# A change to a kernel

A Trainium2 kernel in raw Bass. Each change is traced through the code before it is run; then its result is given, and at the end why.

## The inputs

From the reference program:

~~~python
kernel_name = 'mk_adaln_d2_jaxref_r8_021c7c'
~~~

The reference program's inputs, by name, type and shape:

~~~text
L0_attn_x: float32 [4, 256, 512]
L0_attn_wq: float32 [512, 512]
L0_attn_wk: float32 [512, 128]
L0_attn_wv: float32 [512, 128]
L0_attn_wo: float32 [512, 512]
L0_ffn_gate_w: float32 [16, 512]
L0_ffn_w_gate_up: float32 [16, 256, 512]
L0_ffn_w_down: float32 [16, 512, 128]
L0_ffn_shared_w_gate_up: float32 [1024, 512]
L0_ffn_shared_w_down: float32 [512, 512]
L0_c: float32 [4, 512]
L0_wmod: float32 [512, 3072]
L1_attn_Wq: float32 [4096, 512]
L1_attn_bq: float32 [4096]
L1_attn_Wk: float32 [1024, 512]
L1_attn_bk: float32 [1024]
L1_attn_Wv: float32 [1024, 512]
L1_attn_bv: float32 [1024]
L1_attn_Wo: float32 [512, 4096]
L1_attn_M: float32 [8, 128, 128]
L1_attn_z: float32 [8, 128]
L1_ffn_gate_w: float32 [1376, 512]
L1_ffn_up_w: float32 [1376, 512]
L1_ffn_down_w: float32 [512, 1376]
L1_ffn_gate_scale: float32 []
L1_ffn_up_scale: float32 []
L1_ffn_down_scale: float32 []
L1_c: float32 [4, 512]
L1_wmod: float32 [512, 3072]
~~~

## The kernel

This version passes the check below. Parts that the changes do not touch are left out, as marked.

~~~python
from contextlib import ExitStack
import numpy as np
import concourse.bass as bass
from concourse import mybir
FP = mybir.dt.float32
FR = mybir.dt.float32r
BF = mybir.dt.bfloat16
U32 = mybir.dt.uint32
ALU = mybir.AluOpType
ACT = mybir.ActivationFunctionType
AX = mybir.AxisListType
P = 128
D = 512
KC = D // P
B, S = 4, 256
T = B * S
HALF = T // 2
# ... lines 18 to 26 left out
H1 = 8
G1 = 4
FF = 1376
FFN_W = KC * 2 * P + D
UP_W = KC * 2 * P
MZ = KC * P
MZ_W = P + 2
HEAD_W = KC * P + MZ_W + G1 * D
# ... lines 35 to 41 left out
FFN0, HEADS, FFN1 = range(3)
N_STEPS = {FFN0: SHARED + E, HEADS: H1, FFN1: (FF + P - 1) // P}
SEGMENTS = []
_at = 0
for _kind in (FFN0, HEADS, FFN1):
# ... lines 47 to 49 left out
HEAD0 = 2 * N_STEPS[FFN0]
LAST_STEP = _at - 1
UNITS = 2 * NKV
TURN_Q1 = 1
# ... lines 54 to 67 stand in the diff
    with ctx:
        def sem(name):
            return ctx.enter_context(nc.semaphore(name))
        def sb(name, shape, dt=FP, where=ctx):
            return where.enter_context(nc.sbuf_tensor(name, shape, dt))
        x = sb("x", [P, T // P, D])
        act_hi = sb("act_hi", [P, KC, T], FR)
        act_lo = sb("act_lo", [P, KC, T], FR)
        wmod = sb("wmod", [P, 2, KC, D])
        xn = sb("xn", [P, TH, D])
        h32 = sb("h32", [P, 2, KC, S])
        ident = sb("ident", [P, P])
# ... lines 80 to 85 left out
        mod_row = sb("mod_row", [B, 2, D])
        gate_row = sb("gate_row", [B, 2, D])
        row_of = sb("row_of", [B, B, P])
        modc = sb("modc", [P, 2, MOD_CH * KC, B])
        sign = sb("sign", [B, D])
# ... lines 91 to 99 left out
        bq = sb("bq", [P, H1])
# ... lines 101 to 124 left out
        probsT = sb("probsT", [P, 2, 2, REP * P], FP, early)
        early.close()
        w_in = sb("w_in", [P, 2, HEAD_W])
        w_hi = sb("w_hi", [P, 2, FFN_W], FR)
        w_lo = sb("w_lo", [P, 2, FFN_W], FR)
        silu = sb("silu", [P, 2, HALF])
        inner = sb("inner", [P, 2, HALF])
        inner_hi = sb("inner_hi", [P, 2, HALF], FR)
        inner_lo = sb("inner_lo", [P, 2, HALF], FR)
        share = sb("share", [P, 2, HALF])
        below = sb("below", [P, HALF])
        sig = sb("sig", [P, HALF])
        sig_hi = sb("sig_hi", [P, HALF], FR)
        sig_lo = sb("sig_lo", [P, HALF], FR)
# ... lines 139 to 152 left out
        gate1b = sb("gate1b", [P, B, D])
        gates = sb("gates", [P, 2, B, D])
        heads_out = xn[:, 2:4, :]
        sums = h32[0:VW, 1].rearrange("v k s -> v (k s)").rearrange("v (r q) -> v r q", r=2)
        ps = ctx.enter_context(nc.psum_tensor("ps", [P, 8, 512], FP))
        x_in = [sem(f"x_in{h}") for h in range(2)]
        small_in = sem("small_in")
        late_in = sem("late_in")
# ... lines 161 to 167 stand in the diff
        out_stored = sem("out_stored")
        const_zero = sem("const_zero")
        const_ready = sem("const_ready")
# ... lines 171 to 187 left out
        h32_done = sem("h32_done")
# ... lines 189 to 215 left out
        addend_done = sem("addend_done")
        resid_done = sem("resid_done")
# ... lines 218 to 227 left out
        group_pair = sem("group_pair")
        group_sum = sem("group_sum")
        up_hi = sem("up_hi")
        up_lo = sem("up_lo")
        down_hi = sem("down_hi")
        down_lo = sem("down_lo")
        up_done = sem("up_done")
        down_done = sem("down_done")
# ... lines 236 to 238 left out
        inner_hi_done = sem("inner_hi_done")
        inner_lo_done = sem("inner_lo_done")
        q1_done = sem("q1_done")
        below_done = sem("below_done")
        above_done = sem("above_done")
        elu_done = sem("elu_done")
        sig_done = sem("sig_done")
        sig_hi_done = sem("sig_hi_done")
        sig_lo_done = sem("sig_lo_done")
        den_done = sem("den_done")
        rden_done = sem("rden_done")
        ret_done = sem("ret_done")
        ret_turned = sem("ret_turned")
        block = ctx.enter_context(nc.Block())
        def cols_count(l, q):
            return 4 * l + (0, 1, None, 2, 3)[q]
        def mod_used(at):
# ... lines 256 to 261 stand in the diff
            return next(k for k, _, base, n in SEGMENTS if base <= a < base + n)
        def ffn_count(a):
            return a if a < HEAD0 else a - 2 * H1
        def chunk_of(a, i):
            kind, _, base, _ = next(s for s in SEGMENTS if s[2] <= a < s[2] + s[3])
            return kind, a - base + 2 * i
        @block.sync
        def _(sp):
            for l in range(2):
                sp.dma_start(cond[:, l], d["cond"][l]).then_inc(small_in, 16)
            sp.dma_start(wmod[:, 0], d["wmod"][0, 0]).then_inc(wmod_in[0], 16)
            sp.dma_start(x[:, 0:TH], d["x"][:, 0:TH]).then_inc(x_in[0], 16)
            sp.dma_start(wmod[:, 1], d["wmod"][0, 1]).then_inc(wmod_in[1], 16)
            sp.dma_start(wqkv_in[:], d["wqkv"]).then_inc(wqkv_arrived, 16)
            sp.dma_start(x[:, TH:2 * TH], d["x"][:, TH:2 * TH]).then_inc(x_in[1], 16)
            for j in range(2, 4):
                sp.wait_ge(mod_mm, j - 1)
                sp.dma_start(wmod[:, j % 2], d["wmod"][0, j]).then_inc(wmod_in[j % 2], 16)
            sp.dma_start(wo_in[:], d["wo"]).then_inc(wo_arrived, 16)
            sp.dma_start(gw[:], d["gate_w"]).then_inc(late_in, 16)
            sp.dma_start(bq[:], d["bq"]).then_inc(late_in, 16)
            sp.dma_start(scales[:], d["scales"].to_broadcast([P, 3])).then_inc(late_in, 16)
            sp.wait_ge(ones_ready, 1)
            sp.dma_start(d["comb"][0:SHARED, :].rearrange("s (r t) -> s r t", t=P),
                         ones_row[:].unsqueeze(1).to_broadcast([SHARED, T // P, P])).then_inc(ones_stored, 16)
            for j in range(4, 2 * MOD_CH):
                sp.wait_ge(mod_mm, j - 1)
                sp.dma_start(wmod[:, j % 2], d["wmod"][j // MOD_CH, j % MOD_CH]).then_inc(wmod_in[j % 2], 16)
# ... lines 290 to 300 stand in the diff
                sp.wait_ge(resid_done, 7 + h)
                sp.dma_start(d["out"][:, h * TH:(h + 1) * TH], x[:, h * TH:(h + 1) * TH]).then_inc(out_stored, 16)
            sp.wait_ge(out_stored, 32)
        @block.gpsimd
        def _(pool):
            g = nc.gpsimd
            g.memset(ident[:], 0.0).then_inc(const_zero, 1)
# ... lines 308 to 312 left out
            g.iota(iota_e[:], pattern=[[1, E]], base=0, channel_multiplier=0,
                   allow_small_or_imprecise_dtypes=True).then_inc(const_zero, 1)
            pool.wait_ge(const_zero, 6)
            g.affine_select(out=ident[:], in_=ident[:], compare_op=ALU.not_equal, fill=1.0,
                            base=0, pattern=[[-1, P]], channel_multiplier=1).then_inc(const_ready, 1)
            g.affine_select(out=causal[:], in_=causal[:], compare_op=ALU.is_ge, fill=NEG,
                            base=0, pattern=[[-1, P]], channel_multiplier=1).then_inc(const_ready, 1)
            g.affine_select(out=row_of[:], in_=row_of[:], compare_op=ALU.not_equal, fill=1.0,
                            base=0, pattern=[[-1, B], [0, P]], channel_multiplier=1).then_inc(const_ready, 1)
            def ln_root(n):
                h = slice(n * TH, (n + 1) * TH)
                var, root = (mv0[:, h, 1], rstd0[:, h]) if n < 2 else (mv[:, :, 1], rstd[:])
                pool.wait_ge(ln_stats, n + 1)
                g.tensor_scalar(var_eps[:], var, EPS, 1.0, ALU.add, ALU.mult).then_inc(ln_eps, 1)
                pool.wait_ge(ln_eps, n + 1)
                g.tensor_tensor(root, var_eps[:], minus_half[:], ALU.pow).then_inc(ln_rstd, 1)
            def rest_of_batch(c):
                pool.wait_ge(act_hi_done, c + 1)
                g.tensor_tensor(xa_lo[:], h32[:, 0], xa_hi[:].bitcast(FP), ALU.subtract).then_inc(act_lo_done, 1)
            def rest_of_act(m):
                b = m % B
                pool.wait_ge(act_hi_done, m + 1)
# ... lines 335 to 358 stand in the diff
            ln_root(0)
            ln_root(1)
            rest_of_batch(0)
            with pool.Fori(0, B - 1) as b:
                rest_of_batch(b + 1)
            ln_root(2)
# ... lines 365 to 380 stand in the diff
            act.wait_ge(small_in, 2 * 16)
            a_.activation(silu_c[:], cond[:], ACT.Silu).then_inc(silu_c_done, 1)
            def take_row(at):
# ... lines 384 to 387 left out
                a_.activation(mod_row[:, at % 2], ps[0:B, MOD_BANK[at], :], ACT.Copy).then_inc(row_ev, 1)
            def split_act(m):
                b = m % B
                act.wait_ge(h32_done, m + 1)
                a_.activation(act_hi[:, :, b * S:(b + 1) * S], h32[:, m % 2], ACT.Copy).then_inc(act_hi_done, 1)
            def split_batch(c):
                act.wait_ge(h32_done, c + 1)
                a_.activation(xa_hi[:], h32[:, 0], ACT.Copy).then_inc(act_hi_done, 1)
            def split_qkv(c, j):
                act.wait_ge(qkv_mm, 2 * c + (j + 1))
                a_.activation(q_parts[:, j, :, 0::2, :], ps[:, 4, :].rearrange("p (h e) -> p h e", e=HD)
                              .unsqueeze(2).to_broadcast([P, NH, 2, HD]), ACT.Copy)
                k = ps[:, 5, 0:P].rearrange("p (g e) -> p g e", e=HD)
                a_.activation(k_parts[:, j, :, 0:2, :], k.unsqueeze(2).to_broadcast([P, NKV, 2, HD]),
                              ACT.Copy).then_inc(qkv_hi_done, 1)
            def take_q(c, iblk):
                act.wait_ge(q_turned, 4 * c + (2 * iblk + 1))
                a_.activation(q_stack[:, iblk, 0:PAIRS // 2, :], ps[:, 4:6, :], ACT.Copy).then_inc(q_ev, 1)
            def take_k(c):
                act.wait_ge(k_turned, c + 1)
                a_.activation(k_stack[:, 0:2, :].rearrange("p g t -> p (g t)"), ps[:, 4, :], ACT.Copy).then_inc(k_ev, 1)
# ... lines 409 to 411 left out
            a_.activation(wqkv_hi[:], wqkv_in[:], ACT.Copy).then_inc(wqkv_hi_done, 1)
# ... lines 413 to 418 left out
            a_.activation(wo_hi[:], wo_in[:], ACT.Copy).then_inc(wqkv_hi_done, 1)
# ... lines 420 to 425 left out
            a_.activation(gw_parts[:, :, 0:E], gw[:], ACT.Copy).then_inc(gw_split, 1)
            take_row(5)
            def attend(b, more):
                def take_sums(n):
# ... lines 430 to 432 left out
                    a_.activation(sums[:, n % 2], ps[0:VW, 6, :], ACT.Copy).then_inc(sums_ev, 1)
# ... lines 434 to 455 left out
                a_.activation(act_hi[:, :, b * S:(b + 1) * S] if isinstance(b, int) else act_hi[:, :, bass.ts(b, S)],
                              ps[:, 4:6, :].rearrange("p c (m s) -> p (c m) s", s=S),
                              ACT.Copy).then_inc(heads_hi, 1)
# ... lines 459 to 461 left out
            def take_logits(h):
                act.wait_ge(logits_mm, h + 1)
                a_.activation(logitsT[:], ps[0:2 * E, ROUTE_BANK[h], :], ACT.Copy).then_inc(logits_ev, 1)
            def soften(h):
                act.wait_ge(gap_done, h + 1)
                a_.activation(e2[:], gap[:], ACT.Exp).then_inc(e2_done, 1)
            def store_shares(h):
# ... lines 469 to 471 left out
                a_.activation(combT[:], ps[0:E, SHARES_BANK[h], :], ACT.Copy).then_inc(comb_ev, 1)
                act.wait_ge(comb_ev, h + 1)
                act.dma_start(d["comb"][SHARED:SHARED + E, h * HALF:(h + 1) * HALF], combT[:]).then_inc(comb_stored, 16)
            def gate_rows(c):
                dst = gate1b[:] if c == 3 else gates[:, c % 2]
                act.wait_ge(gate_mm, c + 1)
                if c == 2:
                    act.wait_ge(resid_done, 2)
                a_.activation(dst, ps[:, 0:4, :], ACT.Copy).then_inc(gate_ev, 1)
            gate_rows(0)
            split_act(4)
            split_act(5)
# ... lines 484 to 490 left out
            take_row(MOD_CH + 5)
            gate_rows(3)
            store_shares(0)
# ... lines 494 to 500 stand in the diff
            def split_down(a, i):
                kind, r = kind_of(a), a % 2
# ... lines 503 to 508 stand in the diff
            def split_inner(a, i):
                if a >= 2:
                    act.wait_ge(down_done, a - 1 + 2 * i)
                a_.activation(inner_hi[:, a % 2], inner[:, a % 2], ACT.Copy).then_inc(inner_hi_done, 1)
            def ffn_step(a, i, half, layer0):
                r = a % 2
                if layer0:
                    c = a - half * N_STEPS[FFN0] + 2 * i
                    if a >= 2:
                        act.wait_ge(inner_done, a - 1 + 2 * i)
                    act.dma_start(share[:, r], d["comb"][bass.ds(c, 1), half * HALF:(half + 1) * HALF]
# ... lines 520 to 523 left out
                    act.wait_ge(inner_done, k - 1 + 2 * i)
                gate_scale = one[:, 0:1] if layer0 else scales[:, 0:1]
# ... lines 526 to 551 stand in the diff
            for seg, (kind, half, base, n) in enumerate(SEGMENTS):
# ... lines 553 to 568 stand in the diff
                    if seg == 0 and s == n - 1:
# ... lines 570 to 576 stand in the diff
            links = [0]
            def link(ins):
# ... lines 579 to 582 left out
            v.tensor_copy(ident_r[:], ident[:])
            v.tensor_copy(ident_bf[:], ident[:])
            v.tensor_copy(causal_bf[:], causal[:]).then_inc(const_bf, 1)
            def mod_columns(l, q):
                dve.wait_ge(mod_turned, cols_count(l, q) + 1)
                v.tensor_scalar(modc[:, l, q * KC:(q + 1) * KC, :],
                                ps[:, MOD_BANK[MOD_CH * l + q], 0:KC * B].rearrange("p (m b) -> p m b", b=B),
                                1.0 if q in (1, 4) else 0.0, None, ALU.add).then_inc(mod_cols, 1)
            def make_gate(l, w):
# ... lines 592 to 597 left out
                gate = gate_row[:, w]
                link(v.scalar_tensor_tensor(gate, sign[:], -1.0, row, ALU.add, ALU.mult))
# ... lines 600 to 606 stand in the diff
                for j, t in enumerate(tiles):
                    v.bn_stats(stats[:, j, :], x[:, t, :]).then_inc(ln_tmp, 1)
                dve.wait_ge(ln_tmp, TH * (n + 1))
                for j, t in enumerate(tiles):
# ... lines 611 to 620 stand in the diff
            def norm_batch(c):
                for j in range(2):
                    t = bass.ds(2 * c + j, 1)
                    ins = v.tensor_scalar(xn[:, j:j + 1, :], x[:, t, :], mv0[:, t, 0], rstd0[:, t],
                                          ALU.subtract, ALU.mult)
                ins.then_inc(xn0_done, 1)
            def modulate_batch(c):
                dve.wait_ge(turned, c + 1)
                dve.wait_ge(act_lo_done, c)
                for k in range(KC):
                    src = ps[:, 4 + k // 2, (k % 2) * S:(k % 2 + 1) * S]
                    ins = v.tensor_scalar(h32[:, 0, k, :], src, modc[:, 0, KC + k, bass.ds(c, 1)],
                                          modc[:, 0, k, bass.ds(c, 1)], ALU.mult, ALU.add)
                ins.then_inc(h32_done, 1)
            def rest_of_qkv(c, j):
                dve.wait_ge(qkv_hi_done, 2 * c + (j + 1))
                q = ps[:, 4, :].rearrange("p (h e) -> p h e", e=HD)
                v.tensor_tensor(q_parts[:, j, :, 1::2, :], q.unsqueeze(2).to_broadcast([P, NH, 2, HD]),
                                q_parts[:, j, :, 0::2, :].bitcast(FP), ALU.subtract)
                k = ps[:, 5, 0:P].rearrange("p (g e) -> p g e", e=HD)
                v.tensor_tensor(k_parts[:, j, :, 2:4, :], k.unsqueeze(2).to_broadcast([P, NKV, 2, HD]),
                                k_parts[:, j, :, 0:2, :].bitcast(FP), ALU.subtract)
# ... lines 643 to 653 left out
            def modulate(m, banks):
                ln, b = m // B, m % B
                l, q = ln // 2, 3 * (ln % 2)
                dve.wait_ge(turned, m + 1)
# ... lines 658 to 664 stand in the diff
            def residual(seq, gate, down_scale, bank):
                for j, t in enumerate(half_tiles(seq % 2)):
# ... lines 667 to 678 stand in the diff
            dve.wait_ge(ln_rstd, 1)
            norm_batch(0)
# ... lines 681 to 687 stand in the diff
            dve.wait_ge(wqkv_hi_done, 2)
            v.tensor_tensor(wo_lo[:], wo_in[:], wo_hi[:].bitcast(FP), ALU.subtract).then_inc(wqkv_lo_done, 1)
# ... lines 690 to 698 left out
            v.tensor_tensor(gw_parts[:, :, E:2 * E], gw[:], gw_parts[:, :, 0:E].bitcast(FP), ALU.subtract).then_inc(gw_split, 1)
            dve.wait_ge(ln_rstd, 2)
            def attend(b, more):
# ... lines 702 to 710 left out
                for n in range(UNITS):
# ... lines 712 to 719 left out
                    v.tensor_tensor(shifted[:, r, :, 0:w].rearrange("p (c h) s -> p c h s", c=2), sc,
                                    row_max[:, r, :].rearrange("p (c h) -> p c h", c=2).unsqueeze(3)
                                    .to_broadcast([P, 2, 2, w]), ALU.subtract).then_inc(shift_done, 1)
# ... lines 723 to 741 left out
                lo = act_lo[:, :, b * S:(b + 1) * S] if isinstance(b, int) else act_lo[:, :, bass.ts(b, S)]
                hi = act_hi[:, :, b * S:(b + 1) * S] if isinstance(b, int) else act_hi[:, :, bass.ts(b, S)]
                v.tensor_tensor(lo, ps[:, 4:6, :].rearrange("p c (m s) -> p (c m) s", s=S),
                                hi.bitcast(FP), ALU.subtract).then_inc(heads_taken, 1)
# ... lines 746 to 748 left out
            def route(h):
# ... lines 750 to 752 left out
                v.tensor_tensor(logits[:], logits[:], parts[:, :, 1, :], ALU.add).then_inc(logits_done, 1)
# ... lines 754 to 757 left out
                v.tensor_tensor(gap[:], top8[:, :, 1], top8[:, :, 0], ALU.subtract).then_inc(gap_done, 1)
                link(v.tensor_copy(top_f[:], top_at[:, :, 0:2]))
                dve.wait_ge(e2_done, h + 1)
                link(v.tensor_scalar(w2[:], e2[:], 1.0, None, ALU.add))
# ... lines 762 to 766 left out
                link(ins)
                v.tensor_tensor(pick1[:], pick1[:], pick2[:], ALU.add).then_inc(comb_done, 1)
# ... lines 769 to 779 stand in the diff
            make_gate(1, 0)
            route(0)
# ... lines 782 to 784 left out
            def rest_of_inner(a, i):
                dve.wait_ge(inner_hi_done, a + 1 + 2 * i)
                if a >= 2:
                    dve.wait_ge(down_done, a - 1 + 2 * i)
            def ffn_step(a, i, layer0):
# ... lines 790 to 792 left out
                dst = inner[:, r]
                ins = v.scalar_tensor_tensor(dst, ps[:, 2 * r + 1, :], up_scale, silu[:, r], ALU.mult, ALU.mult)
                if layer0:
# ... lines 796 to 798 left out
                    ins = v.tensor_tensor(dst, inner[:, r], share[:, r], ALU.mult)
                ins.then_inc(inner_done, 1)
                rest_of_inner(a, i)
                v.tensor_tensor(inner_lo[:, r], inner[:, r], inner_hi[:, r].bitcast(FP),
# ... lines 803 to 827 stand in the diff
                    ins = v.tensor_scalar(den[:, c, :], nd[c][:, :, P], DEN_EPS, None, ALU.add)
                ins.then_inc(den_done, 1)
                dve.wait_ge(den_done, k + 1 + 2 * i)
                v.reciprocal(rden[:], den[:]).then_inc(rden_done, 1)
                dve.wait_ge(rden_done, k + 1 + 2 * i)
                for c in range(2):
# ... lines 834 to 857 stand in the diff
            def three(out, w, xs, first, last):
                t_.matmul(out, w[0], xs[0], start=first, stop=False)
                t_.matmul(out, w[0], xs[1], start=False, stop=False)
                return t_.matmul(out, w[1], xs[0], start=False, stop=last)
            def modulation(at):
                pe.wait_ge(wmod_in[at % 2], 16 * (at // 2 + 1))
                for k in range(KC):
                    ins = t_.matmul(ps[0:B, MOD_BANK[at], :], silu_c[:, at // MOD_CH, k, :], wmod[:, at % 2, k, :],
                                    start=k == 0, stop=k == KC - 1)
                ins.then_inc(mod_mm, 1)
            def turn_row(at):
                pe.wait_ge(row_ev, at + 1)
                for m in range(KC):
                    c = m * B
                    ins = t_.transpose(ps[:, MOD_BANK[at], c:c + B], mod_row[:, at % 2, m * P:(m + 1) * P],
                                       ident[0:B, 0:B])
                ins.then_inc(mod_turned, 1)
            def gate_rows(c):
                pe.wait_ge(gate_row_done, c + 1)
                if c >= 1:
                    pe.wait_ge(gate_ev, c)
# ... lines 879 to 889 stand in the diff
                pe.wait_ge(xn0_done, c + 1)
                for k in range(KC):
                    for j in range(2):
                        at = (k % 2) * S + j * P
                        ins = t_.transpose(ps[:, 4 + k // 2, at:at + P], xn[:, j, k * P:(k + 1) * P], ident[:])
                ins.then_inc(turned, 1)
            def project(c, j):
                pe.wait_ge(act_lo_done, c + 1)
                if j == 0:
                    pe.wait_ge(h32_done, c + 1)
                else:
                    pe.wait_ge(qkv_lo_done, 2 * c + 1)
                for bank, cols in ((4, slice(0, D)), (5, slice(D, QKV))):
                    for k in range(KC):
                        ins = three(ps[:, bank, 0:cols.stop - cols.start],
# ... lines 905 to 907 left out
            def stack_q(c, iblk, part):
                if part == 0 and iblk == 0:
                    pe.wait_ge(qkv_lo_done, 2 * c + 2)
                elif part == 0:
# ... lines 912 to 915 left out
                for a in range(PAIRS // 2):
                    h = 2 * (part * PAIRS // 2 + a)
                    both = q_parts[:, iblk, h:h + 2, :, :].rearrange("p h a e -> p (h a e)")
                    ins = t_.matmul(ps[:, 4 + a // 4, (a % 4) * P:(a % 4 + 1) * P], both, ident_r[:],
# ... lines 920 to 951 left out
            def attend(b, more):
# ... lines 953 to 1026 left out
                def turn_heads(iblk):
                    for k in range(KC):
                        c = (k % 2) * S + iblk * P
                        ins = t_.transpose(ps[:, 4 + k // 2, c:c + P], heads_out[:, iblk, k * P:(k + 1) * P], ident[:])
# ... lines 1031 to 1045 left out
            for half in range(2):
                if half == 1:
                    pe.wait_ge(gate_ev, 1)
                for j in range(TH):
                    t = half * TH + j
                    for k in range(KC):
                        ins = three(ps[:, 4 * (1 - half) + j, :],
                                    (act_hi[:, k, t * P:(t + 1) * P], act_lo[:, k, t * P:(t + 1) * P]),
                                    (wo_hi[:, k, :], wo_lo[:, k, :]), k == 0, k == KC - 1)
# ... lines 1055 to 1061 stand in the diff
                if at == 2:
                    turn_row(MOD_CH)
                    turn_row(MOD_CH + 1)
            pe.wait_ge(addend_done, 2)
            gate_rows(1)
            def route(h, bank):
                pe.wait_ge(act_lo_done, 6 + 2 * h)
                cols = slice(h * HALF, (h + 1) * HALF)
                for k in range(KC):
                    for q, xa in enumerate((act_hi, act_lo)):
                        ins = t_.matmul(ps[0:2 * E, bank, :], gw_parts[:, k, :], xa[:, k, cols],
# ... lines 1073 to 1075 left out
                for j in range(TH):
                    ins = t_.transpose(ps[:, bank, 2 * j * E:2 * (j + 1) * E], logitsT[:, j * P:(j + 1) * P],
                                       ident[0:2 * E, 0:2 * E])
                ins.then_inc(logits_turned, 1)
            def turn_shares(h, bank):
                pe.wait_ge(comb_done, h + 1)
                for j in range(TH):
                    ins = t_.transpose(ps[0:E, bank, j * P:(j + 1) * P], pick1[:, j, :], ident[:])
# ... lines 1084 to 1097 left out
            pe.wait_ge(comb_ev, 1)
            def down(a, i, s, seg):
                r = a % 2
# ... lines 1101 to 1107 stand in the diff
                                (w_hi[:, r, UP_W:UP_W + D], w_lo[:, r, UP_W:UP_W + D]), s == 0, last)
                ins.then_inc(down_done, 1)
            def xs_of(half):
                cols = slice(half * HALF, (half + 1) * HALF)
                return lambda k: (act_hi[:, k, cols], act_lo[:, k, cols])
            def ffn_step(a, i, s, seg, half):
                r, xs = a % 2, xs_of(half)
                pe.wait_ge(up_lo, a + 1 + 2 * i)
                if a >= 2:
                    pe.wait_ge(inner_done_of(a - 2), inner_count(a - 2) + 1 + 2 * i)
                for q in range(2):
                    for k in range(KC):
                        c = (2 * k + q) * P
                        ins = three(ps[:, 2 * r + q, :], (w_hi[:, r, c:c + P], w_lo[:, r, c:c + P]), xs(k),
                                    k == 0, k == KC - 1)
                ins.then_inc(up_done, 1)
                if s != 0:
                    down(a - 1, i, None if s is None else s - 1, seg)
            def inner_done_of(a):
                return ret_done if kind_of(a) == HEADS else inner_done
            def inner_count(a):
                if kind_of(a) == HEADS:
# ... lines 1130 to 1179 stand in the diff
                            route(1, ROUTE_BANK[1])
                        else:
                            turn_shares(1, SHARES_BANK[1])
# ... lines 1183 to 1188 stand in the diff
    gu = np.stack([w_gate, w_up])
    gu = gu.reshape(2, P, KC, P).transpose(3, 2, 0, 1).reshape(P, UP_W)
    return np.concatenate([gu, w_down.T], axis=1)
def _by_k(w):
    return np.ascontiguousarray(w.reshape(KC, P, -1).transpose(1, 0, 2))
def kernel(**inputs):
# ... lines 1195 to 1198 left out
    wq = f["L0_attn_wq"].reshape(D, NKV // 2, 2, REP, HD).transpose(0, 1, 3, 2, 4).reshape(D, NH * HD)
# ... lines 1200 to 1202 left out
    ffn0 = [_chunks(sgu[:D][r], sgu[D:][r], sdn[:, r]) for r in rows]
# ... lines 1204 to 1206 left out
    gate, up = (np.pad(f[k], ((0, pad), (0, 0))) for k in ("L1_ffn_gate_w", "L1_ffn_up_w"))
    down = np.pad(f["L1_ffn_down_w"], ((0, 0), (0, pad)))
    rows = [slice(c * P, (c + 1) * P) for c in range(N_STEPS[FFN1])]
    ffn1 = [_chunks(gate[r], up[r], down[:, r]) for r in rows]
    heads = []
    for h in range(H1):
# ... lines 1213 to 1216 left out
        wo = wo.reshape(D, G1, P).transpose(2, 1, 0).reshape(P, G1 * D)
        heads.append(np.concatenate([q, f["L1_attn_M"][h], z, z, wo], axis=1))
    arrays = {
        "x": f["L0_attn_x"].reshape(T // P, P, D).transpose(1, 0, 2),
        "cond": np.stack([f[f"L{l}_c"].reshape(B, KC, P).transpose(2, 1, 0) for l in range(2)]),
        "wmod": np.stack([f[f"L{l}_wmod"].reshape(KC, P, MOD_CH, D).transpose(2, 1, 0, 3) for l in range(2)]),
# ... lines 1223 to 1237 left out
~~~

## The check

Each version is built for the chip and then run in the instruction-level simulator with its race detector on. The run must end, and the outputs must be finite and agree with the reference within bounds. A version can fail by a data race, a semaphore race, a deadlock, NaN or inf, wrong values, a read of memory that it has not written, or a refusal by the build. The simulator fills memory that was never written with NaN and refuses most reads of bytes that still belong to an earlier tile. The race detector takes semaphore waits and drains, with what follows from them, as order. Queue order serves between TensorE's matmuls and transposes, except in the row-tile case below; on another engine it does not order a compute instruction's write after an earlier compute instruction's read, whatever the distance. It also counts as data races, when nothing orders them, two engines on one PSUM bank and 32-partition quadrant, reads included; two matmuls from different row tiles of one tiling mode into one bank and quadrant; and two Pool instructions in which different Q7 cores both read or both write the same 16 partitions, the cores being counted from each operand's start partition. A wait on an engine's compute instruction covers its earlier compute instructions. Most reads of SBUF or PSUM bytes last written under another tensor's name are refused, padding included.

## Change 1, to the kernel above

~~~diff
--- before.py
+++ after.py
@@ -54,14 +54,16 @@
 TURN_XN = 3
 PROJECT = (5, 7)
 TURN_Q0 = 9
+PEELED = 4
+TURNS = (2, 3)
 def steps(eng, base, n, body):
-    pairs = (n - 3) // 2
-    body(base, 0, 0)
-    body(base + 1, 0, 1)
+    pairs = (n - PEELED - 1) // 2
+    for s in range(PEELED):
+        body(base + s, 0, s)
     with eng.Fori(0, pairs) as i:
-        body(base + 2, i, None)
-        body(base + 3, i, None)
-    for s in range(2 + 2 * pairs, n):
+        body(base + PEELED, i, None)
+        body(base + PEELED + 1, i, None)
+    for s in range(PEELED + 2 * pairs, n):
         body(base + s, 0, s)
 def build(nc, d):
     ctx = ExitStack()
@@ -161,7 +163,8 @@
         wqkv_arrived = sem("wqkv_arrived")
         wo_arrived = sem("wo_arrived")
         wmod_in = [sem(f"wmod_in{r}") for r in range(2)]
-        w_arrived = [sem(f"w_arrived{r}") for r in range(2)]
+        up_arrived = [sem(f"up_arrived{r}") for r in range(2)]
+        down_arrived = [sem(f"down_arrived{r}") for r in range(2)]
         ones_stored = sem("ones_stored")
         comb_stored = sem("comb_stored")
         share_in = [sem(f"share_in{r}") for r in range(2)]
@@ -256,6 +259,9 @@
             l, q = at // MOD_CH, at % MOD_CH
             return (gate_row_done, 2 * l + (1 if q == 2 else 2)) if q in (2, 5) else \
                 (mod_turned, cols_count(l, q) + 1)
+        def turn_banks(a, kind):
+            q = 2 * ((a + 1) % 2)
+            return (q, 3 if kind == HEADS and q == 0 else q + 1)
         def half_tiles(half):
             return range(half * TH, (half + 1) * TH)
         def kind_of(a):
@@ -290,11 +296,16 @@
             def load(a, i, s):
                 if a == 0:
                     sp.wait_ge(proj_done, 2)
+                kind, c = chunk_of(a, i)
+                up, end = (MZ + MZ_W, HEAD_W) if kind == HEADS else (UP_W, FFN_W)
+                if a >= 2:
+                    sp.wait_ge(up_lo, a - 1 + 2 * i)
+                sp.dma_start(w_in[:, a % 2, 0:up], d["chunks"][kind][c][..., 0:up]).then_inc(up_arrived[a % 2], 16)
                 if a >= 2:
                     sp.wait_ge(down_lo, a - 1 + 2 * i)
-                kind, c = chunk_of(a, i)
-                width = HEAD_W if kind == HEADS else FFN_W
-                sp.dma_start(w_in[:, a % 2, 0:width], d["chunks"][kind][c]).then_inc(w_arrived[a % 2], 16)
+                    if kind_of(a - 2) != kind:
+                        sp.wait_ge(up_lo, a - 1 + 2 * i)
+                sp.dma_start(w_in[:, a % 2, up:end], d["chunks"][kind][c][..., up:end]).then_inc(down_arrived[a % 2], 16)
             for _, _, base, n in SEGMENTS:
                 steps(sp, base, n, load)
             for h in range(2):
@@ -335,24 +346,22 @@
                 cols = slice(b * S, (b + 1) * S)
                 g.tensor_tensor(act_lo[:, :, cols], h32[:, m % 2], act_hi[:, :, cols].bitcast(FP),
                                 ALU.subtract).then_inc(act_lo_done, 1)
-            def rest_of_weights(a, i):
-                kind = kind_of(a)
-                r = a % 2
-                if kind == HEADS:
-                    q = MZ + MZ_W
-                    k = a - HEAD0
-                    pool.wait_ge(w_arrived[r], 16 * (a // 2 + 1) + 16 * i)
-                    g.tensor_tensor(w_in[:, r, q:q + 2 * D], w_in[:, r, q:q + 2 * D],
-                                    w_in[:, r, q + 2 * D:q + 4 * D], ALU.add).then_inc(group_pair, 1)
-                    pool.wait_ge(group_pair, k + 1 + 2 * i)
-                    g.tensor_tensor(w_in[:, r, q:q + D], w_in[:, r, q:q + D],
-                                    w_in[:, r, q + D:q + 2 * D], ALU.add).then_inc(group_sum, 1)
-                    down, used = q, MZ + MZ_W
-                else:
-                    down, used = UP_W, UP_W
+            def sum_group(a, i):
+                r, k, q = a % 2, a - HEAD0, MZ + MZ_W
+                pool.wait_ge(down_arrived[r], 16 * (a // 2 + 1) + 16 * i)
+                g.tensor_tensor(w_in[:, r, q:q + 2 * D], w_in[:, r, q:q + 2 * D],
+                                w_in[:, r, q + 2 * D:q + 4 * D], ALU.add).then_inc(group_pair, 1)
+                pool.wait_ge(group_pair, k + 1 + 2 * i)
+                g.tensor_tensor(w_in[:, r, q:q + D], w_in[:, r, q:q + D],
+                                w_in[:, r, q + D:q + 2 * D], ALU.add).then_inc(group_sum, 1)
+                pool.wait_ge(group_sum, k + 1 + 2 * i)
+            def rest_of_up(a, i):
+                r, used = a % 2, MZ + MZ_W if kind_of(a) == HEADS else UP_W
                 pool.wait_ge(up_hi, a + 1 + 2 * i)
                 g.tensor_tensor(w_lo[:, r, 0:used], w_in[:, r, 0:used], w_hi[:, r, 0:used].bitcast(FP),
                                 ALU.subtract).then_inc(up_lo, 1)
+            def rest_of_down(a, i):
+                r, down = a % 2, MZ + MZ_W if kind_of(a) == HEADS else UP_W
                 pool.wait_ge(down_hi, a + 1 + 2 * i)
                 g.tensor_tensor(w_lo[:, r, UP_W:UP_W + D], w_in[:, r, down:down + D],
                                 w_hi[:, r, UP_W:UP_W + D].bitcast(FP), ALU.subtract).then_inc(down_lo, 1)
@@ -365,16 +374,30 @@
             rest_of_act(4)
             rest_of_act(5)
             ln_root(3)
-            rest_of_weights(0, 0)
+            rest_of_up(0, 0)
+            rest_of_down(0, 0)
             for seg, (kind, half, base, n) in enumerate(SEGMENTS):
                 def body(a, i, s):
                     if a < LAST_STEP:
-                        rest_of_weights(a + 1, i)
-                    if s in (0, 1) and seg < 5:
-                        rest_of_act(6 + 2 * seg + s)
+                        next_is_head = kind_of(a + 1) == HEADS
+                        if kind == HEADS:
+                            rest_of_up(a + 1, i)
+                            if s != 0:
+                                rest_of_down(a, i)
+                            if next_is_head:
+                                sum_group(a + 1, i)
+                        else:
+                            if next_is_head:
+                                sum_group(a + 1, i)
+                            rest_of_up(a + 1, i)
+                            rest_of_down(a + 1, i)
+                    if s == 0 and 1 <= seg < 5:
+                        ln_root(3 + seg)
+                    if s in TURNS and seg < 5:
+                        rest_of_act(6 + 2 * seg + s - TURNS[0])
                 steps(pool, base, n, body)
-                if seg < 4:
-                    ln_root(4 + seg)
+                if kind == HEADS:
+                    rest_of_down(base + n, 0)
         @block.scalar
         def _(act):
             a_ = nc.scalar
@@ -494,7 +517,7 @@
             def split_up(a, i):
                 kind, r = kind_of(a), a % 2
                 used = MZ + MZ_W if kind == HEADS else UP_W
-                act.wait_ge(w_arrived[r], 16 * (a // 2 + 1) + 16 * i)
+                act.wait_ge(up_arrived[r], 16 * (a // 2 + 1) + 16 * i)
                 if a >= 2:
                     act.wait_ge(up_done, a - 1 + 2 * i)
                 a_.activation(w_hi[:, r, 0:used], w_in[:, r, 0:used], ACT.Copy).then_inc(up_hi, 1)
@@ -503,6 +526,8 @@
                 at = MZ + MZ_W if kind == HEADS else UP_W
                 if kind == HEADS:
                     act.wait_ge(group_sum, a - HEAD0 + 1 + 2 * i)
+                else:
+                    act.wait_ge(down_arrived[r], 16 * (a // 2 + 1) + 16 * i)
                 if a >= 2:
                     act.wait_ge(down_done, a - 1 + 2 * i)
                 a_.activation(w_hi[:, r, UP_W:UP_W + D], w_in[:, r, at:at + D], ACT.Copy).then_inc(down_hi, 1)
@@ -526,26 +551,24 @@
                 a_.activation(silu[:, r], ps[:, 2 * r, :], ACT.Silu, scale=gate_scale).then_inc(silu_done, 1)
                 act.wait_ge(inner_done, k + 1 + 2 * i)
                 split_inner(a, i)
+            def split_retrieved(a, i):
+                act.wait_ge(ret_turned, a - HEAD0 + 1 + 2 * i)
+                act.wait_ge(down_done, a - 1 + 2 * i)
+                a_.activation(inner_hi[:, a % 2], ps[:, 1, :], ACT.Copy).then_inc(inner_hi_done, 1)
             def head_step(a, i, s):
-                r, k = a % 2, a - HEAD0
-                if s != 0:
-                    act.wait_ge(ret_turned, retrieved_before(a) + 2 * i)
-                    act.wait_ge(down_done, a - 2 + 2 * i)
-                    a_.activation(inner_hi[:, 1 - r], ps[:, 2 * (1 - r), :], ACT.Copy).then_inc(inner_hi_done, 1)
+                k = a - HEAD0
                 act.wait_ge(below_done, k + 1 + 2 * i)
                 if k >= 1:
                     act.wait_ge(sig_done, k + 2 * i)
                 a_.activation(silu[:, 0], below[:], ACT.Exp).then_inc(elu_done, 1)
+                split_up(a + 1, i)
                 act.wait_ge(sig_done, k + 1 + 2 * i)
                 if k >= 1:
                     act.wait_ge(up_done, a + 2 * i)
                 a_.activation(sig_hi[:], sig[:], ACT.Copy).then_inc(sig_hi_done, 1)
-            def retrieved_before(a):
-                return a - HEAD0
-            def last_retrieved(a):
-                act.wait_ge(ret_turned, a - HEAD0 + 1)
-                act.wait_ge(down_done, a - 1)
-                a_.activation(inner_hi[:, a % 2], ps[:, 2 * (a % 2), :], ACT.Copy).then_inc(inner_hi_done, 1)
+                if s != 0:
+                    split_down(a, i)
+                    split_retrieved(a - 1, i)
             split_up(0, 0)
             split_down(0, 0)
             act.wait_ge(ones_stored, 16)
@@ -553,16 +576,16 @@
                 if kind == FFN0:
                     act.wait_ge(comb_stored, 16 * (half + 1))
                 def body(a, i, s):
-                    if a < LAST_STEP:
-                        split_up(a + 1, i)
                     if kind == HEADS:
                         head_step(a, i, s)
                     else:
+                        if a < LAST_STEP:
+                            split_up(a + 1, i)
                         ffn_step(a, i, half, kind == FFN0)
-                    if a < LAST_STEP:
-                        split_down(a + 1, i)
-                    if s in (0, 1) and seg < 5:
-                        split_act(6 + 2 * seg + s)
+                        if a < LAST_STEP:
+                            split_down(a + 1, i)
+                    if s in TURNS and seg < 5:
+                        split_act(6 + 2 * seg + s - TURNS[0])
                     if seg == 0 and s == n - 2:
                         take_logits(1)
                         soften(1)
@@ -570,7 +593,8 @@
                         store_shares(1)
                 steps(act, base, n, body)
                 if kind == HEADS:
-                    last_retrieved(base + n - 1)
+                    split_retrieved(base + n - 1, 0)
+                    split_down(base + n, 0)
         @block.vector
         def _(dve):
             v = nc.vector
@@ -600,7 +624,7 @@
                 link(v.tensor_scalar(gate, gate, 0.25, None, ALU.max))
                 v.scalar_tensor_tensor(gate, sign[:], -1.0, gate, ALU.add, ALU.mult).then_inc(gate_row_done, 1)
                 dve.wait_ge(gate_row_done, 2 * l + w + 1)
-            def norm(n):
+            def norm_stats(n):
                 tiles = half_tiles(n % 2)
                 if n < 2:
                     dve.wait_ge(x_in[n % 2], 16)
@@ -611,10 +635,9 @@
                     ins = v.bn_aggr(mv0[:, t, :] if n < 2 else mv[:, j, :], stats[:, j, :])
                 ins.then_inc(ln_stats, 1)
                 dve.wait_ge(ln_stats, n + 1)
-                if n < 2:
-                    return
+            def norm(n):
                 dve.wait_ge(ln_rstd, n + 1)
-                for j, t in enumerate(tiles):
+                for j, t in enumerate(half_tiles(n % 2)):
                     ins = v.tensor_scalar(xn[:, j, :], x[:, t, :], mv[:, j, 0:1], rstd[:, j:j + 1],
                                           ALU.subtract, ALU.mult)
                 ins.then_inc(ln_xn, 1)
@@ -658,7 +681,7 @@
                 if m >= 2:
                     dve.wait_ge(act_lo_done, m - 1)
                 for k in range(KC):
-                    src = ps[:, banks + k // 2, (k % 2) * S:(k % 2 + 1) * S]
+                    src = ps[:, banks[k // 2], (k % 2) * S:(k % 2 + 1) * S]
                     ins = v.tensor_scalar(h32[:, m % 2, k, :], src, modc[:, l, (q + 1) * KC + k, b:b + 1],
                                           modc[:, l, q * KC + k, b:b + 1], ALU.mult, ALU.add)
                 ins.then_inc(h32_done, 1)
@@ -667,12 +690,13 @@
                     ins = v.scalar_tensor_tensor(xn[:, j, :], ps[:, bank + j, :], down_scale,
                                                  gate[:, t // 2, :], ALU.mult, ALU.mult)
                 ins.then_inc(addend_done, 1)
+            def add_residual(seq):
                 dve.wait_ge(addend_done, seq + 1)
                 tiles = half_tiles(seq % 2)
                 v.tensor_tensor(x[:, tiles[0]:tiles[0] + TH, :], x[:, tiles[0]:tiles[0] + TH, :], xn[:],
                                 ALU.add).then_inc(resid_done, 1)
                 dve.wait_ge(resid_done, seq + 1)
-            norm(0)
+            norm_stats(0)
             mod_columns(0, 0)
             mod_columns(0, 1)
             dve.wait_ge(mod_cols, 2)
@@ -681,7 +705,7 @@
             modulate_batch(0)
             dve.wait_ge(wqkv_hi_done, 1)
             v.tensor_tensor(wqkv_lo[:], wqkv_in[:], wqkv_hi[:].bitcast(FP), ALU.subtract).then_inc(wqkv_lo_done, 1)
-            norm(1)
+            norm_stats(1)
             rest_of_qkv(0, 0)
             make_gate(0, 0)
             rest_of_qkv(0, 1)
@@ -769,11 +793,15 @@
             dve.wait_ge(proj_done, 1)
             dve.wait_ge(gate_ev, 1)
             residual(0, gates[:, 0], 1.0, 4)
+            add_residual(0)
+            norm_stats(2)
             norm(2)
-            modulate(4, 4)
-            modulate(5, 6)
+            modulate(4, (4, 5))
+            modulate(5, (6, 7))
             dve.wait_ge(proj_done, 2)
             residual(1, gates[:, 0], 1.0, 0)
+            add_residual(1)
+            norm_stats(3)
             norm(3)
             mod_columns(1, 0)
             mod_columns(1, 1)
@@ -803,25 +831,10 @@
                                 ALU.subtract).then_inc(inner_lo_done, 1)
             def rest_of_retrieved(a, i):
                 rest_of_inner(a, i)
-                v.tensor_tensor(inner_lo[:, a % 2], ps[:, 2 * (a % 2), :], inner_hi[:, a % 2].bitcast(FP),
+                v.tensor_tensor(inner_lo[:, a % 2], ps[:, 1, :], inner_hi[:, a % 2].bitcast(FP),
                                 ALU.subtract).then_inc(inner_lo_done, 1)
-            def head_step(a, i, s):
+            def retrieve(a, i):
                 r, k = a % 2, a - HEAD0
-                if s != 0:
-                    rest_of_retrieved(a - 1, i)
-                dve.wait_ge(q1_done, k + 1 + 2 * i)
-                if k >= 1:
-                    dve.wait_ge(elu_done, k + 2 * i)
-                bias = bq[:, bass.ds(k % H1 + 2 * i, 1)]
-                v.tensor_scalar(below[:], ps[:, 2 * r, :], bias, 0.0, ALU.add, ALU.min).then_inc(below_done, 1)
-                v.tensor_scalar(silu[:, 1], ps[:, 2 * r, :], bias, 0.0, ALU.add, ALU.max).then_inc(above_done, 1)
-                dve.wait_ge(above_done, k + 1 + 2 * i)
-                dve.wait_ge(elu_done, k + 1 + 2 * i)
-                if k >= 1:
-                    dve.wait_ge(sig_lo_done, k + 2 * i)
-                v.tensor_tensor(sig[:], silu[:, 0], silu[:, 1], ALU.add).then_inc(sig_done, 1)
-                dve.wait_ge(sig_hi_done, k + 1 + 2 * i)
-                v.tensor_tensor(sig_lo[:], sig[:], sig_hi[:].bitcast(FP), ALU.subtract).then_inc(sig_lo_done, 1)
                 dve.wait_ge(up_done, a + 1 + 2 * i)
                 nd = [ps[:, c, 0:2 * MZ_W].rearrange("p (t w) -> p t w", w=MZ_W) for c in (1, 3)]
                 for c in range(2):
@@ -834,24 +847,50 @@
                     ins = v.tensor_tensor(inner[:, r, c * S:(c + 1) * S].rearrange("p (t e) -> p t e", t=2),
                                           nd[c][:, :, 0:P], rden[:, c, :].unsqueeze(2).to_broadcast([P, 2, P]), ALU.mult)
                 ins.then_inc(ret_done, 1)
+            def head_step(a, i, s):
+                k = a - HEAD0
+                dve.wait_ge(q1_done, k + 1 + 2 * i)
+                if k >= 1:
+                    dve.wait_ge(elu_done, k + 2 * i)
+                bias = bq[:, bass.ds(k % H1 + 2 * i, 1)]
+                q = ps[:, 2 * (a % 2), :]
+                v.tensor_scalar(below[:], q, bias, 0.0, ALU.add, ALU.min).then_inc(below_done, 1)
+                v.tensor_scalar(silu[:, 1], q, bias, 0.0, ALU.add, ALU.max).then_inc(above_done, 1)
+                dve.wait_ge(above_done, k + 1 + 2 * i)
+                dve.wait_ge(elu_done, k + 1 + 2 * i)
+                if k >= 1:
+                    dve.wait_ge(sig_lo_done, k + 2 * i)
+                v.tensor_tensor(sig[:], silu[:, 0], silu[:, 1], ALU.add).then_inc(sig_done, 1)
+                if s != 0:
+                    retrieve(a - 1, i)
+                dve.wait_ge(sig_hi_done, k + 1 + 2 * i)
+                v.tensor_tensor(sig_lo[:], sig[:], sig_hi[:].bitcast(FP), ALU.subtract).then_inc(sig_lo_done, 1)
+                if s != 0:
+                    rest_of_retrieved(a - 1, i)
             for seg, (kind, half, base, n) in enumerate(SEGMENTS):
                 def body(a, i, s):
                     if kind == HEADS:
                         head_step(a, i, s)
                     else:
                         ffn_step(a, i, kind == FFN0)
-                    if s in (0, 1) and seg < 5:
-                        modulate(6 + 2 * seg + s, 2 * ((a + 1) % 2))
+                    if s == 0 and seg >= 1:
+                        add_residual(1 + seg)
+                        if seg < 5:
+                            norm_stats(3 + seg)
+                    if s == 1 and 1 <= seg < 5:
+                        norm(3 + seg)
+                    if s in TURNS and seg < 5:
+                        modulate(6 + 2 * seg + s - TURNS[0], turn_banks(a, kind))
                     if seg == 0 and s == n - 2:
                         route(1)
                 steps(dve, base, n, body)
                 if kind == HEADS:
+                    retrieve(base + n - 1, 0)
                     rest_of_retrieved(base + n - 1, 0)
                 dve.wait_ge(down_done, base + n)
                 gate = (gates[:, 1], gates[:, 0], gate1b[:])[kind]
                 residual(2 + seg, gate, scales[:, 2:3] if kind == FFN1 else 1.0, 4)
-                if seg < 4:
-                    norm(4 + seg)
+            add_residual(7)
         @block.tensor
         def _(pe):
             t_ = nc.tensor
@@ -879,11 +918,11 @@
                 for b in range(B):
                     ins = t_.matmul(ps[:, b, :], row_of[:, b, :], gate_row[:, c % 2, :], start=True, stop=True)
                 ins.then_inc(gate_mm, 1)
-            def turn(m, bank):
+            def turn(m, banks):
                 for k in range(KC):
                     for j in range(2):
                         c = (k % 2) * S + j * P
-                        ins = t_.transpose(ps[:, bank + k // 2, c:c + P],
+                        ins = t_.transpose(ps[:, banks[k // 2], c:c + P],
                                            xn[:, 2 * (m % 2) + j, k * P:(k + 1) * P], ident[:])
                 ins.then_inc(turned, 1)
             def turn_batch(c):
@@ -1055,7 +1094,7 @@
                 ins.then_inc(proj_done, 1)
             for m in (4, 5):
                 pe.wait_ge(ln_xn, 1)
-                turn(m, 4 + 2 * (m % 2))
+                turn(m, (4 + 2 * (m % 2), 5 + 2 * (m % 2)))
             for at, freed in ((0, 5), (1, 5), (2, 6), (3, 6)):
                 pe.wait_ge(h32_done, freed)
                 modulation(MOD_CH + at)
@@ -1101,7 +1140,7 @@
                 pe.wait_ge(down_lo, a + 1 + 2 * i)
                 pe.wait_ge(inner_lo_done, a + 1 + 2 * i)
                 if s == 0:
-                    pe.wait_ge(resid_done, seg + 2)
+                    pe.wait_ge(addend_done, seg + 2)
                 last = s is not None and s == SEGMENTS[seg][3] - 1
                 for j in range(TH):
                     ins = three(ps[:, 4 + j, :], (inner_hi[:, r, j * P:(j + 1) * P], inner_lo[:, r, j * P:(j + 1) * P]),
@@ -1130,50 +1169,51 @@
                     return a - HEAD0
                 return ffn_count(a)
             def turn_retrieved(a, i):
-                r, k = a % 2, a - HEAD0
-                pe.wait_ge(ret_done, k + 1 + 2 * i)
+                pe.wait_ge(ret_done, a - HEAD0 + 1 + 2 * i)
                 for j in range(TH):
-                    ins = t_.transpose(ps[:, 2 * r, j * P:(j + 1) * P], inner[:, r, j * P:(j + 1) * P], ident[:])
+                    ins = t_.transpose(ps[:, 1, j * P:(j + 1) * P], inner[:, a % 2, j * P:(j + 1) * P], ident[:])
                 ins.then_inc(ret_turned, 1)
-            def head_step(a, i, s, seg, half):
-                r, xs, k_ = a % 2, xs_of(half), a - HEAD0
+            def query(a, i, half):
+                r, xs = a % 2, xs_of(half)
                 pe.wait_ge(up_lo, a + 1 + 2 * i)
                 for k in range(KC):
-                    if k == KC // 2 and s != 0:
-                        turn_retrieved(a - 1, i)
                     ins = three(ps[:, 2 * r, :], (w_hi[:, r, k * P:(k + 1) * P], w_lo[:, r, k * P:(k + 1) * P]),
                                 xs(k), k == 0, k == KC - 1)
                 ins.then_inc(q1_done, 1)
-                if s != 0:
-                    down(a - 1, i, None if s is None else s - 1, seg)
+            def retrieve(a, i):
+                r, k_ = a % 2, a - HEAD0
                 pe.wait_ge(sig_lo_done, k_ + 1 + 2 * i)
                 if k_ >= 1:
-                    pe.wait_ge(ret_done, k_ + 2 * i)
+                    pe.wait_ge(inner_lo_done, a + 2 * i)
                 for j in range(TH):
                     c = (j % 2) * MZ_W
                     ins = three(ps[:, 2 * (j // 2) + 1, c:c + MZ_W],
                                 (sig_hi[:, j * P:(j + 1) * P], sig_lo[:, j * P:(j + 1) * P]),
                                 (w_hi[:, r, MZ:MZ + MZ_W], w_lo[:, r, MZ:MZ + MZ_W]), True, True)
                 ins.then_inc(up_done, 1)
+            def head_step(a, i, s, seg, half):
+                query(a, i, half)
+                if s != 0:
+                    retrieve(a - 1, i)
+                if s not in (0, 1):
+                    down(a - 2, i, None if s is None else s - 2, seg)
+                if s != 0:
+                    turn_retrieved(a - 1, i)
             for seg, (kind, half, base, n) in enumerate(SEGMENTS):
                 pe.wait_ge(act_lo_done, 6 + 2 * seg)
                 def body(a, i, s):
-                    s_at = a - base
-                    if s_at in (1, 2) and seg < 5:
-                        pe.wait_ge(h32_done, 6 + 2 * seg + s_at)
                     if seg == 0 and s == n - 1:
                         pe.wait_ge(logits_done, 2)
                     if seg == 1 and s == 0:
                         pe.wait_ge(comb_ev, 2)
                     (head_step if kind == HEADS else ffn_step)(a, i, s, seg, half)
-                    if s in (0, 1) and seg < 5:
-                        m = 6 + 2 * seg + s
+                    if s in TURNS and seg < 5:
+                        m = 6 + 2 * seg + s - TURNS[0]
                         pe.wait_ge(ln_xn, m // 2 - 1)
-                        if kind == HEADS:
-                            pe.wait_ge(ret_done, a - HEAD0 + 1)
-                        elif a >= 1:
+                        if kind != HEADS:
                             pe.wait_ge(inner_done_of(a - 1), inner_count(a - 1) + 1)
-                        turn(m, 2 * ((a + 1) % 2))
+                        turn(m, turn_banks(a, kind))
+                        pe.wait_ge(h32_done, m + 1)
                     if seg == 0 and s in (n - 2, n - 1):
                         pe.wait_ge(inner_done_of(a - 1), inner_count(a - 1) + 1)
                         if s == n - 2:
@@ -1183,6 +1223,8 @@
                 steps(pe, base, n, body)
                 a = base + n - 1
                 if kind == HEADS:
+                    retrieve(a, 0)
+                    down(a - 1, 0, n - 2, seg)
                     turn_retrieved(a, 0)
                 down(a, 0, n - 1, seg)
 def _chunks(w_gate, w_up, w_down):
~~~

### Trace

1. The diff, in order.
- `steps`: four peeled trips instead of two; `TURNS = (2, 3)`.
- Semaphores: `w_arrived` splits into `up_arrived[2]` and `down_arrived[2]`.
- `turn_banks`: a bank pair for the turned activations, (0, 3) or (2, 3) in HEADS.
- `load`: one DMA into `w_in` becomes two, columns 0:up and up:end, each with its own wait.
- Pool: `rest_of_weights` becomes `sum_group`, `rest_of_up`, `rest_of_down`; `ln_root(3+seg)` moves to s == 0.
- ACT: `split_up` and `split_down` wait on the new semaphores; `split_retrieved` reads bank 1; `head_step` is reordered.
- DVE: `norm` splits into `norm_stats` and `norm`; `residual` splits off `add_residual`; `retrieve` runs one step late.
- PE: `query` and `retrieve` split, `down` lags two heads, retrieved data turn into bank 1, and PE waits for `h32_done` after `turn`.

2. `steps`. With n = 8, pairs = (8-5)//2 = 1: trips 0..3, then 4 and 5, then 6 and 7. With n = 11, pairs = 3: 0..3, 4..9, then 10. Every step is run once. In the loop the largest a+1 offset is 4+2*pairs, which is at most n-1, so `kind_of(a + 1)` stays right.

3. Arrival counts. Does one `up_arrived[r]` have two DMAs in flight? The DMA for a waits `up_lo` >= a-1, which covers `rest_of_up(a-2)`, itself after `split_up(a-2)` waited for the arrival. Likewise `down_lo` >= a-1 closes `down_arrived`. No mixing of increments.

4. Head pipeline, tested for a cycle. PE at head a: `query(a)` needs `up_lo` a+1; Pool gives it in body(a-1) after ACT's `split_up(a)` in `head_step(a-1)`. `split_up(a)` waits `up_done` >= a-1, the `retrieve(a-2)` that PE runs in `head_step(a-1)`. Then `retrieve(a-1)` needs `sig_lo_done` of a-1 and `inner_lo_done` >= a-1, both from DVE's `head_step(a-1)`. `down(a-2)` needs `down_lo` a-1, from Pool body(a-2). `turn_retrieved(a-1)` waits for DVE's `retrieve(a-1)`, which DVE runs after `sig(a)`, needing `q1_done` and ACT's Exp. ACT then runs `split_down(a)` (`down_done` >= a-1, satisfied by `down(a-2)`) and `split_retrieved(a-1)`. DVE's `rest_of_retrieved(a-1)` follows. No cycle appears here.

5. Head PSUM banks. Bank 1 holds numerators, then turned data. ACT reads it after `ret_turned`, DVE after `inner_hi_done`, and the next `retrieve` waits `inner_lo_done`. At s == 2 (a even, since HEAD0 is even) the turn uses (2, 3): bank 2 was read by DVE before `sig_lo_done` of a-1, and bank 3 before `ret_done` of a-1, both awaited by PE. At s == 3 the pair is (0, 3), and bank 0 of a-1 is free by the same waits. PE then waits `h32_done` m+1 before reusing the banks. Order holds.

6. Layer norm order. `residual` writes `xn`; `add_residual(1 + seg)` and `norm_stats(3 + seg)` run at s == 0, `norm` at s == 1. `norm(2)` makes `ln_xn` 1, so `norm(3+seg)` makes 2+seg, which is the m//2 - 1 that PE awaits for m = 6+2*seg. `ln_root(3 + seg)` in Pool at s == 0 waits for `ln_stats`, which DVE gives without needing later Pool work. The down banks are freed by `addend_done` seg+2, which is `residual(1+seg)`. This closes.

7. The `w_in` regions by kind. D = 512, P = 128, KC = 4: FFN up is 0:1024 and down 1024:1536. HEADS has MZ = 512, MZ_W = 130: up is 0:642, down 642:2690. Within one kind the two regions are disjoint.

8. FFN0 to HEADS. Up 0:642 falls in the old up region, covered by `up_lo` >= a-1. Down 642:2690 touches old up and old down; `down_lo` >= a-1 and the extra `if kind_of(a - 2) != kind:` wait on `up_lo` cover both.

9. HEADS to FFN1. The code iterates kinds in the order FFN0, HEADS, FFN1. HEAD0 = 2*N_STEPS[FFN0] fits two segments a kind. Take a = F, the first FFN1 step; a-2 is a head. The up DMA writes `w_in[:, 0, 0:1024]`, of which 642:1024 is head F-2's down region. What holds that DMA back? Only `sp.wait_ge(up_lo, a - 1 + 2 * i)`, i.e. `rest_of_up(F-2)`. The `down_lo` wait comes after this DMA on the SP queue.

10. Does `rest_of_up(F-2)` imply the head's down use is finished? Pool body(F-3) runs `rest_of_up(F-2)`, then `rest_of_down(F-3)`, then `sum_group(F-2)`. The increment therefore fires before `sum_group(F-2)` reads 642:2690 and writes 642:1666. `rest_of_down(F-2)`, reading 642:1154, stands in body(F-2), later still. ACT's `split_down(F-2)` runs in `head_step(F-2)`, also later than the `split_up(F-2)` of `head_step(F-3)`.

11. Could an earlier SP wait cover it? `load(F-1)` waits `down_lo` >= F-2, so `rest_of_down(F-3)` only. That precedes `sum_group(F-2)`. Even the down DMA of F-2, which fills 642:2690, is awaited by Pool in `sum_group(F-2)`, not by SP. The Trainium skill's DMA page says that DMAs through the same engine are not ordered and that the completion semaphore is the ordering available, so SP queue order does not help.

12. So the up DMA of F is unordered against Pool's group sum, ACT's `split_down(F-2)` and Pool's `rest_of_down(F-2)` on 642:1024. Step F+1 repeats it in slot 1 against head F-1. The added cross-kind wait guards the second DMA with `up_lo`, which serves the other transition only.

13. Weighing. Nothing in the printed lines hangs before FFN1, and the earlier segments' accesses traced above are ordered. The missing order at F holds on every schedule, and a detector counting waits should report it before any output is compared; corrupted head weights would be the secondary symptom. The forecast is a data race on `w_in` at the HEADS to FFN1 boundary.

Verdict before the run: it fails with a data race (chance of passing: 4 in 100).

### Result

The version failed with a data race.

~~~text
RaceCondition: Single-core race (core 0)
WRITE(w_in) without proper synchronization with prior op WRITE(w_in) that updates down_arrived0 to 448, but this WRITE only waited on down_arrived0 >= 432. Both are SDMA packets (numbered per (queue, engine) ring, over the whole run, in the order their producers registered them): prior is packets on HWDGE queue of SP (qSPDynamicHW) engines 0,1,2,3,4,5,6,7,8,9,10,11,12,13,14,15 (#131 on engine 0); current is packets on HWDGE queue of SP (qSPDynamicHW) engines 0,1,2,3,4,5,6,7,8,9,10,11,12,13,14,15 (#134 on engine 0): same ring (engine 0), but no packet from #131 up to (not including) #134 carrie [cut]
Prior Instruction I-285 :  SP DMACopy wait:S[down_lo]>=53 out=[dt.float32@w_in_set+642:[[5380, 128], [1, 2048]]] in=[dt.float32@in_heads_set+2066562:[[2690, 128], [1, 2048]]] queue=qSPDynamicHW mode=Copy oob_is_err=True cce_op=AluOpType.bypass single_packet=False ant_dge_precooked=True  update:S[down_arrived0]+=16
Current Instruction I-291 :  SP DMACopy wait:S[up_lo]>=55 out=[dt.float32@w_in_set:[[5380, 128], [1, 1024]]] in=[dt.float32@in_ffn1_set:[[1536, 128], [1, 1024]]] queue=qSPDynamicHW mode=Copy oob_is_err=True cce_op=AluOpType.bypass single_packet=False ant_dge_precooked=True  update:S[up_arrived0]+=16
~~~

## Trying a fix

Steps 9 to 12 found it: I-291 is the up DMA of step 56, holding only up_lo>=55; I-285, the down DMA of head 54, raises down_arrived0 to 448. A repair can supply down_lo>=55 before the up DMA at this kind change; step 57 needs 56.

~~~diff
--- before.py
+++ after.py
@@ -301,4 +301,6 @@
                 if a >= 2:
                     sp.wait_ge(up_lo, a - 1 + 2 * i)
+                if a >= 2 and kind_of(a - 2) != kind:
+                    sp.wait_ge(down_lo, a - 1 + 2 * i)
                 sp.dma_start(w_in[:, a % 2, 0:up], d["chunks"][kind][c][..., 0:up]).then_inc(up_arrived[a % 2], 16)
                 if a >= 2:
~~~

The wait for down_lo 55 follows the down_arrived wait, the group sum, split_down(54) and the last read of the old down columns. Pool gives it in body(54), before rest_of_up(56), so no cycle appears; step 57 gets 56 from body(55). Kind changes fall on peeled steps, so the counts are static. The remaining risk is a second fault in FFN1 or the residual tail that the early stop hid. Chance of passing: 86 in 100.

The patched version passed the check.

The pass confirms that `down_lo` before the up DMA supplies the missing order, though the patched version was not run on a chip. It cures the fault and keeps the split within each kind. It gives up the early up load at kind changes, including FFN0 to HEADS, where 0:642 misses the old down columns. The later cross-kind `up_lo` wait stays redundant and could go. The wait at step 57 was not tested alone.

## Why change 1 failed

By the Trainium skill's DMA page, what a kernel has to order a DMA's write after an earlier DMA's write is the earlier one's completion semaphore, on one queue too. A write after an earlier write is not ordered even within one ring. Before the change, one DMA carried the whole width behind `down_lo`, so no part of a new chunk could reach the slot early. A chip is exposed too: FFN1 weights can overwrite head weights not yet summed, or be overwritten (not run).

The trace in hindsight. The forecast was right, by the right cause. Steps 9 to 11 decided it: `rest_of_up(F-2)` precedes `sum_group(F-2)`, and `load(F-1)` proves only `rest_of_down(F-3)`. The message names the two DMAs, which step 11 reached; the reads of step 12 overlap the same bytes and were not reported.

Step 12 is false in "which serves the other transition only": that wait serves none, since the same `up_lo` threshold is awaited before the up DMA a few lines earlier. Step 12's second site, F+1 in slot 1, was not reached by the failing run; the patched version's wait covers it as well. Step 9's segment order is confirmed by the message's step numbers.

To carry over. When one load is split into parts with separate release waits, check at each change of layout which old region every new part overlaps, and whether its wait covers the last user and the last DMA of that region.
